# A change to a kernel

A Trainium2 kernel in raw Bass. Each change is traced through the code before it is run; then its result is given, and at the end why.

## The inputs

From the reference program:

~~~python
kernel_name = 'mk_rec_standalone_d1_rec_r8_2739f8'
_drawn_inputs = setup_inputs
def setup_inputs(seed: int=0):
    np.random.seed(seed)
    _w = jnp.asarray
    def _rec_inputs():
        import jax
        import jax.numpy as jnp
        _rk = jax.random.key(seed)
        r_diag_idx = jax.random.randint(jax.random.fold_in(_rk, 1), (2048, 32, 8), 0, 12500, jnp.int32)
        r_proc_idx = jax.random.randint(jax.random.fold_in(_rk, 2), (2048, 32, 8), 0, 12500, jnp.int32)
        return (r_diag_idx, r_proc_idx)
    r_diag_idx, r_proc_idx = _rec_inputs()
    def _L0_rec_setup():
        import jax, jax.numpy as jnp
        import numpy as np
        def _pool(embedding, idx):
            e = embedding[idx]
            return e.mean(axis=2).sum(axis=1)
        def _lstm(x, W_ih, W_hh, b_ih, b_hh):
            H = W_hh.shape[1]
            gx = x @ W_ih.T + (b_ih + b_hh)
            def step(carry, gx_t):
                h, c = carry
                gates = gx_t + h @ W_hh.T
                i, f, g, o = jnp.split(gates, 4)
                i, f, o = (jax.nn.sigmoid(i), jax.nn.sigmoid(f), jax.nn.sigmoid(o))
                g = jnp.tanh(g)
                c = f * c + i * g
                h = o * jnp.tanh(c)
                return ((h, c), h)
            h0 = jnp.zeros((H,), x.dtype)
            c0 = jnp.zeros((H,), x.dtype)
            _, hs = jax.lax.scan(step, (h0, c0), gx)
            return hs
        key = jax.random.key(seed)
        ks = jax.random.split(key, 12)
        T, A, B = (1024, 32, 8)
        V, D = (12500, 128)
        H1, H2, C = (512, 256, 100)
        s = 0.05
        return {'diag_idx': jax.random.randint(ks[0], (T, A, B), 0, V), 'proc_idx': jax.random.randint(ks[1], (T, A, B), 0, V), 'embedding': jax.random.normal(ks[2], (V, D), jnp.float32) * s, 'W_ih': jax.random.normal(ks[3], (4 * H1, 2 * D), jnp.float32) * s, 'W_hh': jax.random.normal(ks[4], (4 * H1, H1), jnp.float32) * s, 'b_ih': jax.random.normal(ks[5], (4 * H1,), jnp.float32) * s, 'b_hh': jax.random.normal(ks[6], (4 * H1,), jnp.float32) * s, 'W1': jax.random.normal(ks[7], (H2, H1), jnp.float32) * s, 'b1': jax.random.normal(ks[8], (H2,), jnp.float32) * s, 'W_out': jax.random.normal(ks[9], (C, H2), jnp.float32) * s, 'b_out': jax.random.normal(ks[10], (C,), jnp.float32) * s}
    _L0_rec_all = _L0_rec_setup()
    _L0_rec_in = {k: v for k, v in _L0_rec_all.items() if k in ('embedding', 'W_ih', 'W_hh', 'b_ih', 'b_hh', 'W1', 'b1', 'W_out', 'b_out')}
    del _L0_rec_all
    return {'r_diag_idx': r_diag_idx, 'r_proc_idx': r_proc_idx, 'L0_rec_embedding': _L0_rec_in['embedding'], 'L0_rec_W_ih': _L0_rec_in['W_ih'], 'L0_rec_W_hh': _L0_rec_in['W_hh'], 'L0_rec_b_ih': _L0_rec_in['b_ih'], 'L0_rec_b_hh': _L0_rec_in['b_hh'], 'L0_rec_W1': _L0_rec_in['W1'], 'L0_rec_b1': _L0_rec_in['b1'], 'L0_rec_W_out': _L0_rec_in['W_out'], 'L0_rec_b_out': _L0_rec_in['b_out']}
def setup_inputs(seed=0):
    import zlib
    import numpy as np
    out = dict(_drawn_inputs(seed))
    spreads = {}
    factors = {}
    for name, (base, spread) in spreads.items():
        noise = np.random.default_rng([zlib.crc32(name.encode()), seed]).standard_normal(out[name].shape)
        drawn = base * np.exp(spread * noise) if base else spread * noise
        out[name] = jnp.asarray(drawn.astype(out[name].dtype))
    for name, factor in factors.items():
        out[name] = (out[name] * factor).astype(out[name].dtype)
    return out
~~~

## The kernel

This version passes the check below.

~~~python
from contextlib import ExitStack
import concourse.bass as bass
from concourse import mybir
ALU = mybir.AluOpType
ACT = mybir.ActivationFunctionType
AX = mybir.AxisListType
F32 = mybir.dt.float32
BF16 = mybir.dt.bfloat16
I32 = mybir.dt.int32
I16 = mybir.dt.int16
P = 128
T = 2048
V, D = 12500, 128
POOLED = 256
MEAN_OVER = 8
HALVES = POOLED // P
ROWS = 2 * T
LO = 128
HI = -(-V // LO)
BLOCK = 128
BLOCKS = ROWS // BLOCK
UNIT = 8
UNITS = BLOCK // UNIT
CODE = LO + HI
TCHUNKS = 7
THI = HI // TCHUNKS
STAGED = 4
GXBUFS = 4
H = 512
G4 = 4 * H
KH = H // P
NJ = H // P
CH = 32
L = T // CH
WARM = 52
TOL = 2.0 ** -19
H2 = 256
C = 100
FIRST = L - WARM
WARM_BLOCKS = WARM // 2
HALF = UNITS // 2
FIRST_STEPS = 3
WARM_END = FIRST_STEPS + WARM_BLOCKS
SPLIT_AT = [[7 * (k // 2) + at[k % 2] for k in range(TCHUNKS)] for at in ((-2, 0), (1, 4), (6, 9))]
GIF, OUTG = (0, 0, 384), (1, 384, 128)
def lstm_kernel(nc, raw_idx, table, w_ih, w_hh, b_ih, b_hh, w1, b1, w_out, b_out, out):
    ctx = ExitStack()
    with ctx:
        def sb(name, shape, dt):
            return ctx.enter_context(nc.sbuf_tensor(name, shape, dt))
        def sem(name):
            return ctx.enter_context(nc.semaphore(name))
        tparts = sb("tparts", [P, 3 * HI * D], BF16)
        counts = sb("counts", [P, 2 * HI * BLOCK], BF16)
        codes = sb("codes", [P, 2 * UNIT * HALVES * CODE], BF16)
        whh = sb("whh", [P, KH * G4], F32)
        wih_sb = sb("wih", [P, 2 * G4], F32)
        bias3 = sb("bias3", [P, G4], BF16)
        raw = sb("raw", [P, 2, BLOCK * HALVES], I32)
        lo2 = sb("lo2", [P, BLOCK * HALVES, 2], I16)
        hi2 = sb("hi2", [P, BLOCK * HALVES, 2], I16)
        ramp = sb("ramp", [P, LO], I16)
        ramp32 = counts[:, 0:2 * LO].bitcast(I32)
        ident = sb("ident", [P, P], F32)
        shift = sb("shift", [P, P], F32)
        biassel = sb("biassel", [P, CH], BF16)
        ones = sb("ones", [P, P], F32)
        xparts = sb("xparts", [P, 2, 3 * D], F32)
        xT_new = sb("xT_new", [P, 2, BLOCK], F32)
        gx_new = sb("gx_new", [P, 2, 4 * P], F32)
        tparts_v = tparts[:, :].rearrange("p (h n d) -> p h n d", n=3, d=D)
        def parts(hi):
            return tparts[:, hi * 3 * D:(hi + 1) * 3 * D]
        def tpart(n, k):
            return tparts_v[:, k * THI:(k + 1) * THI, n, :]
        def cnt(buf):
            return counts[:, buf * HI * BLOCK:(buf + 1) * HI * BLOCK].rearrange("p (h r) -> p h r", r=BLOCK)
        UC = UNIT * HALVES
        def lo_codes(buf):
            at = buf * UC * CODE
            return codes[:, at:at + UC * LO].rearrange("p (c v) -> p c v", v=LO)
        def hi_codes(buf):
            at = buf * UC * CODE + UC * LO
            return codes[:, at:at + UC * HI].rearrange("p (c v) -> p c v", v=HI)
        SW = THI * D
        first_stage = counts[:, HI * BLOCK:HI * BLOCK + 2 * (TCHUNKS - STAGED) * SW].bitcast(F32)
        def stage(k):
            if k < TCHUNKS - STAGED:
                return first_stage[:, k * SW:(k + 1) * SW]
            k -= TCHUNKS - STAGED
            return whh[:, k * SW:(k + 1) * SW]
        def stage_v(k):
            return stage(k).rearrange("p (h d) -> p h d", d=D)
        bias = wih_sb[:, 0:G4]
        wih = wih_sb[:, :].rearrange("p (k n) -> p k n", k=2)
        hs = counts[:, 0:2 * KH * T].bitcast(F32).rearrange("p (k c l) -> p k c l", k=KH, c=CH)
        hs_flat = counts[:, 0:2 * KH * T].bitcast(F32).rearrange("p (k t) -> p k t", k=KH)
        rest = tparts[:, :].bitcast(F32)
        taken = [0]
        def carve(n):
            taken[0] += n
            return rest[:, taken[0] - n:taken[0]]
        def tile(name, n):
            return sb(name, [P, n], F32)[:, :]
        gc = tile("gc", 2 * P)
        sig_if = tile("sig_if", 2 * P)
        products = tile("products", 2 * P)
        tanh_g, c_now = gc[:, 0:P], gc[:, P:2 * P]
        tanh_c = products[:, 0:P]
        sig_o, h_now = (tile(name, P) for name in ("sig_o", "h_now"))
        hT = [tile(f"hT{i}", P) for i in range(2)]
        start = carve(2 * P)
        gx_old = carve(GXBUFS * 4 * P).rearrange("p (m n) -> p m n", m=GXBUFS)
        diff = carve(2 * P)
        sq = carve(2 * P)
        agree = carve(2 * P)
        agree_row = carve(1)
        redo = carve(1).bitcast(I32)
        w1_sb = carve(KH * H2).rearrange("p (k n) -> p k n", k=KH)
        wo_sb = carve(2 * C).rearrange("p (k n) -> p k n", k=2)
        b1_sb = carve(2)
        bo_sb = carve(C)
        h1 = [carve(2 * 512).rearrange("p (m n) -> p m n", m=2) for _ in range(2)]
        out_sb = carve(T // P * C).rearrange("p (n c) -> p n c", c=C)
        whh_v = whh[:, :].rearrange("p (k n) -> p k n", k=KH)
        ps = ctx.enter_context(nc.psum_tensor("ps", [P, 8, 512], F32))
        X_BANK = 4
        T_BANK = 6
        S_BANK = 7
        def xT_ps(par):
            return ps[:, T_BANK, par * BLOCK:(par + 1) * BLOCK]
        hT_ps = ps[:, T_BANK, 2 * P:3 * P]
        seam_ps = ps[:, T_BANK, 2 * P:4 * P]
        votes_ps = ps[0:1, S_BANK, 0:1]
        def early(par):
            return lambda rows, s: ps[rows, S_BANK, 0:3 * P] if s == 0 else ps[rows, X_BANK + par, 3 * P:4 * P]
        def later(par):
            return lambda rows, s: ps[rows, 2 * par + s, 0:(3 * P if s == 0 else P)]
        EVERY = slice(0, P)
        raw_in = [sem(f"raw_in{i}") for i in range(2)]
        decoded = sem("decoded")
        codes_ready = sem("codes_ready")
        counts_full = sem("counts_full")
        counts_out = sem("counts_out")
        x_full = sem("x_full")
        x_out = sem("x_out")
        x_half = sem("x_half")
        x_summed = sem("x_summed")
        xT_full = sem("xT_full")
        xT_out = sem("xT_out")
        gx_full = sem("gx_full")
        gx_out = sem("gx_out")
        gx_kept = [sem(f"gx_kept{i}") for i in range(2)]
        table_in = [sem(f"table_in{k}") for k in range(TCHUNKS)]
        tail_zero = sem("tail_zero")
        top_done, mid_done, low_done = sem("top_done"), sem("mid_done"), sem("low_done")
        rest1_done, rest2_done = sem("rest1_done"), sem("rest2_done")
        ones_set, ident_set, shift_set, biassel_set = (sem(x) for x in ("ones_set", "ident_set", "shift_set",
                                                                         "biassel_set"))
        ramp_ready = sem("ramp_ready")
        blank = sem("blank")
        whh_in, wih_in, bias_in, head_in = sem("whh_in"), sem("wih_in"), sem("bias_in"), sem("head_in")
        bias_zero = sem("bias_zero")
        biassel_zero = sem("biassel_zero")
        bias_split, bias_rest, bias3_zero = sem("bias_split"), sem("bias_rest"), sem("bias3_zero")
        warm_c_zero = sem("warm_c_zero")
        seam1 = sem("seam1")
        seam1_set = sem("seam1_set")
        seam2 = sem("seam2")
        compare = sem("compare")
        compare_step = sem("compare_step")
        agree_sum = sem("agree_sum")
        redo_set = sem("redo_set")
        restarted = sem("restarted")
        start_kept = sem("start_kept")
        h1_full = sem("h1_full")
        h1_ready = sem("h1_ready")
        y_full = sem("y_full")
        y_out = sem("y_out")
        stored = sem("stored")
        gx_dram = nc.dram_tensor("gx_dram", (L, P, 4 * P), F32, kind="Internal").ap()
        class Run:
            def __init__(self, name, keep):
                self.keep = keep
                self.x_in = [sem(f"{name}_x_in{i}") for i in range(GXBUFS)]
                self.full = [sem(f"{name}_full{s}") for s in range(2)]
                self.gates = self.full if keep else [sem(f"{name}_gates{s}") for s in range(2)]
                self.gif = sem(name + "_gif")
                self.tc = sem(name + "_tc")
                self.o = sem(name + "_o")
                self.terms = sem(name + "_terms")
                self.c = sem(name + "_c")
                self.h = sem(name + "_h")
                self.turned = sem(name + "_turned")
                self.hT = sem(name + "_hT")
                self.kept = sem(name + "_kept")
        warm = Run("warm", False)
        main = Run("main", True)
        again = Run("again", True)
        def redo_needed(eng, n):
            eng.wait_ge(redo_set, n + 1)
            return eng.If(eng.value_load(redo[0:1, 0:1], min_val=0, max_val=1) > 0)
        block = ctx.enter_context(nc.Block())
        @block.sync
        def _(sp):
            def load_raw(b, buf):
                sp.dma_start(raw[:, buf, :], raw_idx[b]).then_inc(raw_in[buf], 16)
            load_raw(0, 0)
            load_raw(1, 1)
            full = table[0:(HI - 1) * LO, :].rearrange("(h l) d -> l h d", l=LO)
            for k in range(TCHUNKS):
                if k == 1:
                    sp.wait_ge(bias_zero, 1)
                    for q in range(3):
                        sp.dma_start(bias[32 * q:32 * q + 1, :], b_ih).then_inc(bias_in, 16)
                        sp.dma_start(bias[32 * q + 1:32 * q + 2, :], b_hh).then_inc(bias_in, 16)
                if k < TCHUNKS - 1:
                    sp.dma_start(stage(k).rearrange("p (h d) -> p h d", d=D),
                                 full[:, k * THI:(k + 1) * THI, :]).then_inc(table_in[k], 16)
                else:
                    sp.dma_start(stage(k)[:, 0:(THI - 1) * D].rearrange("p (h d) -> p h d", d=D),
                                 full[:, k * THI:HI - 1, :]).then_inc(table_in[k], 16)
                    sp.wait_ge(tail_zero, 1)
                    sp.dma_start(stage(k)[0:V - (HI - 1) * LO, (THI - 1) * D:THI * D],
                                 table[(HI - 1) * LO:V, :]).then_inc(table_in[k], 16)
            def next_raw(b, buf):
                sp.wait_ge(decoded, 2 * b + 2)
                load_raw(b + 2, buf)
            def keep_gx(s, buf, step):
                sp.wait_ge(gx_out, 2 * s + 2)
                sp.dma_start(gx_dram[step], gx_new[:, buf, :]).then_inc(gx_kept[buf], 16)
            for b in range(3):
                next_raw(b, b % 2)
                if b == 1:
                    sp.wait_ge(low_done, TCHUNKS)
                    sp.dma_start(whh[:, :], w_hh).then_inc(whh_in, 16)
                    sp.wait_ge(bias_split, 3)
                    sp.dma_start(wih_sb[:, :], w_ih).then_inc(wih_in, 16)
            with sp.Fori(0, WARM_BLOCKS // 2) as i:
                for e in range(2):
                    next_raw(2 * i + e + 3, 1 - e)
                    for half in range(2):
                        s = 2 * (2 * i + e) + half
                        keep_gx(s, half, s + FIRST)
            for b in range(WARM_BLOCKS, BLOCKS):
                if b + 5 < BLOCKS:
                    next_raw(b + 3, (b + 3) % 2)
                for half in range(2):
                    keep_gx(2 * b + half, half, 2 * (b - WARM_BLOCKS) + half)
            def load_gx(r, step, m):
                sp.dma_start(gx_old[:, m, :], gx_dram[step]).then_inc(r.x_in[m], 16)
            def run(r, base):
                for m in range(GXBUFS):
                    load_gx(r, m, m)
                with sp.Fori(1, L // GXBUFS) as i:
                    for m in range(GXBUFS):
                        sp.wait_ge(r.full[1], base + GXBUFS * i + m - (GXBUFS - 1))
                        load_gx(r, GXBUFS * i + m, m)
            sp.wait_ge(x_full, BLOCKS)
            for buf in range(2):
                sp.wait_ge(gx_kept[buf], 16 * BLOCKS)
            run(main, 0)
            with redo_needed(sp, 0):
                run(again, 0)
                with redo_needed(sp, 1):
                    with sp.Fori(1, CH - 1) as n:
                        sp.wait_ge(again.full[1], n * L)
                        run(again, n * L)
                sp.nop()
            sp.wait_ge(x_full, BLOCKS)
            sp.dma_start(w1_sb, w1.rearrange("p (k n) -> p k n", k=KH)).then_inc(head_in, 16)
            sp.dma_start(wo_sb, w_out.rearrange("p (k n) -> p k n", k=2)).then_inc(head_in, 16)
            sp.dma_start(b1_sb, b1).then_inc(head_in, 16)
            sp.dma_start(bo_sb[0:1, :], b_out).then_inc(head_in, 16)
            out_v = out.rearrange("(n p) c -> p n c", p=P)
            for n in range(4):
                sp.wait_ge(y_out, 4 * n + 4)
                sp.dma_start(out_v[:, 4 * n:4 * n + 4, :], out_sb[:, 4 * n:4 * n + 4, :]).then_inc(stored, 16)
            sp.wait_ge(stored, 16 * 4)
        @block.tensor
        def _(pe):
            def histogram(b, u, first_block=False):
                lo, hi = lo_codes(u % 2), hi_codes(u % 2)
                pe.wait_ge(codes_ready, b * UNITS + u + 1)
                if not (first_block and u < 2):
                    pe.wait_ge(counts_out, b * UNITS + u - 1)
                for r in range(UNIT):
                    at = HI * (r % 4)
                    for half in range(HALVES):
                        col = r * HALVES + half
                        mm = nc.tensor.matmul(ps[:, 2 * (u % 2) + r // 4, at:at + HI], lo[:, col, :], hi[:, col, :],
                                              start=(half == 0), stop=(half == HALVES - 1))
                mm.then_inc(counts_full, 1)
            def pool_slice(b, par, u, of, table_waits=False):
                if u == 0:
                    pe.wait_ge(counts_out, b * UNITS + UNITS)
                c = cnt(par)
                for hi in range(HI * u // of, HI * (u + 1) // of):
                    if table_waits and (hi % THI == 0 or hi == HI * u // of):
                        pe.wait_ge(low_done, hi // THI + 1)
                    mm = nc.tensor.matmul(ps[:, X_BANK + par, 0:3 * D], c[:, hi, :], parts(hi),
                                          start=(hi == 0), stop=(hi == HI - 1))
                if u == of - 1:
                    mm.then_inc(x_full, 1)
            def quad(j):
                return slice(CH * j, CH * j + CH)
            def bias_part(place, seg):
                s, c0, n = seg
                for j in range(NJ):
                    nc.tensor.matmul(place(quad(j), s), biassel[:, :],
                                     bias3[:, j * 512 + c0:j * 512 + c0 + n], start=True, stop=False)
            def x_part(place, seg, x, ks=(0, 1)):
                s, c0, n = seg
                for k in ks:
                    for j in range(NJ):
                        mm = nc.tensor.matmul(place(quad(j), s), x[:, CH * k:CH * k + CH],
                                              wih[:, k, j * 512 + c0:j * 512 + c0 + n],
                                              start=False, stop=(k == 1))
                return mm
            def h_part(r, place, seg, par, ks=range(KH)):
                s, c0, n = seg
                for k in ks:
                    for j in range(NJ):
                        mm = nc.tensor.matmul(place(quad(j), s), hT[par][:, CH * k:CH * k + CH],
                                              whh_v[:, k, j * 512 + c0:j * 512 + c0 + n],
                                              start=(k == 0 and not r.keep), stop=(k == KH - 1))
                if KH - 1 in ks:
                    mm.then_inc(r.full[s], 1)
            def turn_h(r, s):
                pe.wait_ge(r.h, s + 1)
                nc.tensor.transpose(hT_ps, h_now, ident[:, :]).then_inc(r.turned, 1)
            def turn_x(b, par):
                pe.wait_ge(x_summed, b + 1)
                nc.tensor.transpose(xT_ps(par), xparts[:, par, 0:D], ident[:, :]).then_inc(xT_full, 1)
            def gx_gif(par, x, ks):
                if 0 in ks:
                    bias_part(early(par), GIF)
                mm = x_part(early(par), GIF, x, ks)
                if 1 in ks:
                    mm.then_inc(gx_full, 1)
            def gx_o(par, x):
                bias_part(early(par), OUTG)
                x_part(early(par), OUTG, x).then_inc(gx_full, 1)
            def x_of(par, half):
                return xT_new[:, par, half * 2 * CH:(half + 1) * 2 * CH]
            def beside(u, b, par, steps):
                v, half = u % HALF, u // HALF
                s, place = 2 * b + half, early(1 - par)
                if steps:
                    if v == 0:
                        pe.wait_ge(gx_out, 2 * s + 1)
                        pe.wait_ge(warm.hT, s + 1)
                        h_part(warm, place, GIF, half, (0, 1))
                    if v in (1, 2):
                        h_part(warm, place, GIF, half, (v + 1,))
                if v == 3:
                    if half == 0:
                        pe.wait_ge(x_out, b + 2)
                    elif not steps:
                        pe.wait_ge(gx_out, 2 * s)
                    gx_o(1 - par, x_of(par, half))
                if v == 4 and steps:
                    pe.wait_ge(gx_out, 2 * s + 2)
                    h_part(warm, place, OUTG, half)
                if v == 5:
                    if steps:
                        pe.wait_ge(warm.gif, s + 1)
                    else:
                        pe.wait_ge(gx_out, 2 * s + 1)
                    if half == 1:
                        pe.wait_ge(xT_out, b + 2)
                    gx_gif(1 - par, x_of(half ^ par, 1 - half), (0,))
                if v == 6:
                    gx_gif(1 - par, x_of(half ^ par, 1 - half), (1,))
            def body(b, par, table_waits=False, pool=True, turn=True, x=True, steps=True):
                for u in range(UNITS):
                    histogram(b, u, first_block=not pool)
                    if x and steps and u % HALF == HALF - 1:
                        turn_h(warm, 2 * (b - 3) + u // HALF)
                    if pool:
                        pool_slice(b - 1, 1 - par, u, UNITS, table_waits)
                    if x:
                        beside(u, b - 3, 1 - par, steps)
                    if turn and u == 2:
                        if not steps and b == WARM_END:
                            pe.wait_ge(seam1_set, 1)
                        turn_x(b - 2, par)
            body(0, 0, pool=False, turn=False, x=False)
            body(1, 1, table_waits=True, turn=False, x=False)
            body(2, 0, x=False)
            pe.wait_ge(bias_split, 3)
            pe.wait_ge(bias3_zero, 1)
            pe.wait_ge(biassel_set, 1)
            pe.wait_ge(wih_in, 16)
            pe.wait_ge(xT_out, 1)
            gx_gif(1, x_of(0, 0), (0, 1))
            pe.wait_ge(whh_in, 16)
            with pe.Fori(0, WARM_BLOCKS // 2) as i:
                for e in range(2):
                    body(2 * i + e + 3, 1 - e)
            def seam(done):
                nc.tensor.matmul(seam_ps[:, 0:P], shift[:, :], c_now, start=True, stop=True)
                nc.tensor.matmul(seam_ps[:, P:2 * P], h_now, shift[:, :], start=True, stop=True).then_inc(done, 1)
            pe.wait_ge(warm.hT, WARM + 1)
            pe.wait_ge(shift_set, 1)
            seam(seam1)
            for b in range(WARM_BLOCKS + 3, BLOCKS):
                body(b, b % 2, steps=False)
            def gx(s, seg):
                par = s // 2 % 2
                pe.wait_ge(gx_out, 2 * s - 1 if seg is GIF else 2 * s)
                if seg is GIF:
                    gx_gif(par, x_of(par, s % 2), (0, 1))
                else:
                    gx_o(1 - par, x_of(par, s % 2))
            s = 2 * (BLOCKS - 3)
            pool_slice(BLOCKS - 1, 1, 0, 2)
            turn_x(BLOCKS - 2, 0)
            pe.wait_ge(x_out, BLOCKS - 1)
            gx(s, OUTG)
            gx(s + 1, GIF)
            gx(s + 1, OUTG)
            pool_slice(BLOCKS - 1, 1, 1, 2)
            pe.wait_ge(xT_out, BLOCKS - 1)
            gx(s + 2, GIF)
            pe.wait_ge(x_out, BLOCKS)
            gx(s + 2, OUTG)
            gx(s + 3, GIF)
            turn_x(BLOCKS - 1, 1)
            gx(s + 3, OUTG)
            pe.wait_ge(xT_out, BLOCKS)
            for t in (s + 4, s + 5):
                gx(t, GIF)
                gx(t, OUTG)
            def gx_part(r, place, m, loads):
                pe.wait_ge(r.x_in[m], loads)
                for g, c0, n in (GIF, OUTG):
                    nc.tensor.matmul(place(EVERY, g), ident[:, :], gx_old[:, m, c0:c0 + n], start=True, stop=False)
            def step(r, s, q, loads):
                par = q % 2
                h_part(r, later(par), GIF, par)
                h_part(r, later(par), OUTG, par)
                if loads is not None:
                    gx_part(r, later(1 - par), (q + 1) % GXBUFS, loads)
                turn_h(r, s)
                pe.wait_ge(r.hT, s + 1)
            def run(r, base, turns, begin):
                gx_part(r, later(0), 0, turns + 16)
                begin()
                with pe.Fori(0, L // 4 - 1) as i:
                    for q in range(4):
                        step(r, base + 4 * i + q, q, turns + 16 * i + (32 if q == 3 else 16))
                for q in range(4):
                    step(r, base + L - 4 + q, q, turns + 4 * L if q < 3 else None)
            run(main, 0, 0, lambda: pe.wait_ge(seam1_set, 1))
            def vote(n):
                seam(seam2)
                pe.wait_ge(compare, n + 1)
                nc.tensor.matmul(votes_ps, agree_row, ones[:, 0:1], start=True, stop=True)\
                    .then_inc(agree_sum, 1)
            vote(0)
            pe.wait_ge(main.kept, L + 2)
            with redo_needed(pe, 0):
                pe.wait_ge(restarted, 1)
                run(again, 0, 0, lambda: None)
                vote(1)
                pe.wait_ge(again.kept, L + 2)
                with redo_needed(pe, 1):
                    with pe.Fori(1, CH - 1) as n:
                        seam(seam2)
                        pe.wait_ge(restarted, n + 1)
                        run(again, n * L, n * 4 * L, lambda: None)
                    pe.wait_ge(again.kept, (CH - 1) * L + 2)
                pe.nop()
            pe.wait_ge(head_in, 64)
            def hidden(n):
                for m in range(2):
                    q = 2 * n + m
                    if q >= 4:
                        pe.wait_ge(h1_ready, q - 3)
                    for k in range(KH):
                        mm = nc.tensor.matmul(ps[:, q % 4, :], w1_sb[:, k, m * P:(m + 1) * P],
                                              hs_flat[:, k, 512 * n:512 * n + 512],
                                              start=(k == 0), stop=(k == KH - 1))
                    mm.then_inc(h1_full, 1)
            def head(n):
                pe.wait_ge(h1_ready, 2 * n + 2)
                for t in range(4):
                    y = 4 * n + t
                    if y >= 2:
                        pe.wait_ge(y_out, y - 1)
                    o = ps[:, 4 + y % 2, 0:C]
                    nc.tensor.matmul(o, ones[0:1, :], bo_sb[0:1, :], start=True, stop=False)
                    for m in range(2):
                        mm = nc.tensor.matmul(o, h1[n % 2][:, m, P * t:P * t + P], wo_sb[:, m, :],
                                              start=False, stop=(m == 1))
                    mm.then_inc(y_full, 1)
            hidden(0)
            for n in range(4):
                if n < 3:
                    hidden(n + 1)
                head(n)
        @block.scalar
        def _(act):
            def split(part_n, k):
                if part_n == 0:
                    act.wait_ge(table_in[k], 32 if k == TCHUNKS - 1 else 16)
                else:
                    act.wait_ge((rest1_done, rest2_done)[part_n - 1], k + 1)
                nc.scalar.activation(tpart(part_n, k), stage_v(k), ACT.Copy)\
                    .then_inc((top_done, mid_done, low_done)[part_n], 1)
            def take_counts(b, par, g):
                act.wait_ge(counts_full, b * UNITS + g + 1)
                at = ps[:, 2 * (g % 2):2 * (g % 2) + 2, 0:4 * HI].rearrange("p b (r h) -> p h b r", h=HI)
                nc.scalar.activation(cnt(par)[:, :, g * UNIT:(g + 1) * UNIT].rearrange("p h (b r) -> p h b r", b=2),
                                     at, ACT.Copy).then_inc(counts_out, 1)
            def x_rows_out(b, par):
                act.wait_ge(x_full, b + 1)
                nc.scalar.activation(xparts[:, par, :], ps[:, X_BANK + par, 0:3 * D], ACT.Copy,
                                     scale=1.0 / MEAN_OVER).then_inc(x_out, 1)
            def x_turned_out(b, par):
                act.wait_ge(xT_full, b + 1)
                nc.scalar.activation(xT_new[:, par, :], xT_ps(par), ACT.Copy).then_inc(xT_out, 1)
            def gx_gif_out(s, buf, par, kept):
                if kept is not None:
                    act.wait_ge(gx_kept[buf], kept)
                act.wait_ge(gx_full, 2 * s + 1)
                nc.scalar.activation(gx_new[:, buf, 0:3 * P], early(par)(EVERY, 0), ACT.Copy).then_inc(gx_out, 1)
            def gx_o_out(s, buf, par):
                act.wait_ge(gx_full, 2 * s + 2)
                nc.scalar.activation(gx_new[:, buf, 3 * P:4 * P], early(par)(EVERY, 1), ACT.Copy).then_inc(gx_out, 1)
            def act_gif(r, s, place):
                act.wait_ge(r.gates[0], s + 1)
                nc.scalar.activation(sig_if, place(EVERY, 0)[:, P:3 * P], ACT.Sigmoid)
                nc.scalar.activation(tanh_g, place(EVERY, 0)[:, 0:P], ACT.Tanh).then_inc(r.gif, 1)
            def act_o(r, s, place):
                act.wait_ge(r.gates[1], s + 1)
                nc.scalar.activation(sig_o, place(EVERY, 1), ACT.Sigmoid).then_inc(r.o, 1)
            def act_c(r, s):
                act.wait_ge(r.c, s + 1)
                nc.scalar.activation(tanh_c, c_now, ACT.Tanh).then_inc(r.tc, 1)
            def body(b, par, turn=True, x=True, steps=True, splits=None):
                if turn:
                    x_rows_out(b - 2, par)
                for u in range(UNITS):
                    take_counts(b, par, u)
                    if splits is not None:
                        splits(b * UNITS + u)
                    if turn and u == 3:
                        x_turned_out(b - 2, par)
                    if x:
                        v, half = u % HALF, u // HALF
                        s = 2 * (b - 3) + half
                        if v == 3:
                            if steps:
                                act_gif(warm, s, early(par))
                            gx_o_out(s, half, par)
                        if steps and v == 4:
                            act_c(warm, s)
                        if steps and v == 5:
                            act_o(warm, s, early(par))
                        if v == 6:
                            first = half == 0 and b is FIRST_STEPS
                            gx_gif_out(s + 1, 1 - half, par, None if first else 16 * (b - 3 + half))
                        if v == 7:
                            if steps:
                                act.wait_ge(warm.turned, s + 1)
                                nc.scalar.activation(hT[1 - half], hT_ps, ACT.Copy).then_inc(warm.hT, 1)
            act.wait_ge(ones_set, 1)
            nc.scalar.activation(xparts[:, 0, 0:1], ones[:, 0:1], ACT.Sigmoid)
            nc.scalar.activation(hT[0], ones[:, :], ACT.Copy, scale=0.0).then_inc(warm.hT, 1)
            def split_biases():
                act.wait_ge(bias_in, 16 * 6)
                nc.scalar.activation(bias3[0:96, :], bias[0:96, :], ACT.Copy).then_inc(bias_split, 1)
                act.wait_ge(bias_rest, 1)
                nc.scalar.activation(bias3[32:64, :], bias[32:64, :], ACT.Copy)
                nc.scalar.activation(bias3[64:96, :], bias[64:96, :], ACT.Copy).then_inc(bias_split, 1)
                act.wait_ge(bias_rest, 2)
                nc.scalar.activation(bias3[64:96, :], bias[64:96, :], ACT.Copy).then_inc(bias_split, 1)
            def splits(unit):
                for k in range(TCHUNKS):
                    for part_n in range(3):
                        if unit == SPLIT_AT[part_n][k]:
                            split(part_n, k)
            split(0, 0)
            body(0, 0, turn=False, x=False, splits=splits)
            act.wait_ge(low_done, TCHUNKS - STAGED)
            body(1, 1, turn=False, x=False, splits=splits)
            split_biases()
            body(2, 0, x=False)
            gx_gif_out(0, 0, 1, None)
            body(FIRST_STEPS, 1)
            with act.Fori(0, WARM_BLOCKS // 2 - 1) as i:
                for e in range(2):
                    body(2 * i + e + 4, e)
            body(WARM_BLOCKS + 2, 0)
            for b in range(WARM_BLOCKS + 3, BLOCKS):
                body(b, b % 2, steps=False)
            def gx_out_of(s, seg):
                if seg is GIF:
                    gx_gif_out(s, s % 2, 0, 16 * (s // 2))
                else:
                    gx_o_out(s, s % 2, 1 - s // 2 % 2)
            s = 2 * (BLOCKS - 3)
            x_rows_out(BLOCKS - 2, 0)
            x_turned_out(BLOCKS - 2, 0)
            for t, seg in ((s, OUTG), (s + 1, GIF), (s + 1, OUTG)):
                gx_out_of(t, seg)
            x_rows_out(BLOCKS - 1, 1)
            for t, seg in ((s + 2, GIF), (s + 2, OUTG), (s + 3, GIF)):
                gx_out_of(t, seg)
            x_turned_out(BLOCKS - 1, 1)
            for t, seg in ((s + 3, OUTG), (s + 4, GIF), (s + 4, OUTG), (s + 5, GIF), (s + 5, OUTG)):
                gx_out_of(t, seg)
            def run(r, base):
                with act.Fori(0, L // 2) as i:
                    for par in range(2):
                        s = base + 2 * i + par
                        act_gif(r, s, later(par))
                        act_o(r, s, later(par))
                        act_c(r, s)
            run(main, 0)
            with redo_needed(act, 0):
                run(again, 0)
                with redo_needed(act, 1):
                    with act.Fori(1, CH - 1) as n:
                        run(again, n * L)
                act.nop()
            act.wait_ge(head_in, 64)
            for n in range(4):
                if n >= 2:
                    act.wait_ge(y_full, 4 * (n - 1))
                for m in range(2):
                    q = 2 * n + m
                    act.wait_ge(h1_full, q + 1)
                    nc.scalar.activation(h1[n % 2][:, m, :], ps[:, q % 4, :], ACT.Relu,
                                         bias=b1_sb[:, m:m + 1]).then_inc(h1_ready, 1)
        @block.vector
        def _(dve):
            nc.vector.memset(biassel[:, :], 0.0).then_inc(biassel_zero, 1)
            dve.wait_ge(biassel_zero, 1)
            for q in range(3):
                last = nc.vector.memset(biassel[32 * q:32 * q + 2, :], 1.0)
            last.then_inc(biassel_set, 1)
            dve.wait_ge(ramp_ready, 1)
            nc.vector.tensor_copy(ramp[:, :], ramp32).then_inc(ramp_ready, 1)
            dve.wait_ge(ramp_ready, 2)
            def decode(b, buf):
                dve.wait_ge(raw_in[buf], 16 * b + 16)
                low16 = raw[:, buf, :].bitcast(I16).rearrange("p (c e) -> p c e", e=2)[:, :, 0:1]\
                    .to_broadcast([P, BLOCK * HALVES, 2])
                nc.vector.tensor_scalar(lo2[:, :, :], low16, LO - 1, None, ALU.bitwise_and).then_inc(decoded, 1)
                nc.vector.tensor_scalar(hi2[:, :, :], low16, 7, None, ALU.logical_shift_right).then_inc(decoded, 1)
            def one_hot(codes_v, n, pairs, u):
                c = pairs[:, UC * u:UC * u + UC, :].unsqueeze(2).to_broadcast([P, UC, n // 2, 2])
                r = ramp[:, 0:n].rearrange("p (v e) -> p v e", e=2).unsqueeze(1).to_broadcast([P, UC, n // 2, 2])
                return nc.vector.tensor_tensor(codes_v.rearrange("p c (v e) -> p c v e", e=2), c, r, ALU.is_equal)
            def add_gx(r, s, par, buf, seg):
                g, c0, n = seg
                dve.wait_ge(r.full[g], s + 1)
                at = early(par)(EVERY, g)
                nc.vector.tensor_tensor(at, at, gx_new[:, buf, c0:c0 + n], ALU.add).then_inc(r.gates[g], 1)
            def dve_c(r, s):
                dve.wait_ge(r.gif, s + 1)
                nc.vector.tensor_tensor(products, sig_if, gc, ALU.mult).then_inc(r.terms, 1)
                dve.wait_ge(r.terms, s + 1)
                nc.vector.tensor_tensor(c_now, products[:, 0:P], products[:, P:2 * P], ALU.add).then_inc(r.c, 1)
            def dve_h(r, s):
                dve.wait_ge(r.o, s + 1)
                dve.wait_ge(r.tc, s + 1)
                nc.vector.tensor_tensor(h_now, sig_o, tanh_c, ALU.mult).then_inc(r.h, 1)
            def dve_hT(r, s, par):
                if r.keep:
                    dve.wait_ge(r.kept, s + 1)
                dve.wait_ge(r.turned, s + 1)
                nc.vector.tensor_copy(hT[1 - par], hT_ps).then_inc(r.hT, 1)
            def body(b, buf, turn, steps=True, first=False):
                if not first:
                    dve.wait_ge(codes_ready, b * UNITS)
                decode(turn, buf)
                dve.wait_ge(decoded, 2 * b + 2)
                for u in range(UNITS):
                    if not (first and u < 2):
                        dve.wait_ge(counts_full, b * UNITS + u - 1)
                    one_hot(lo_codes(u % 2), LO, lo2, u)
                    one_hot(hi_codes(u % 2), HI, hi2, u).then_inc(codes_ready, 1)
                    if steps:
                        s = 2 * (b - 3) + u // HALF
                        if u % HALF == 4:
                            add_gx(warm, s, buf, u // HALF, GIF)
                        if u % HALF == 5:
                            dve_c(warm, s)
                        if u % HALF == 6:
                            add_gx(warm, s, buf, u // HALF, OUTG)
                        if u % HALF == 7:
                            dve_h(warm, s)
            nc.vector.memset(c_now, 0.0).then_inc(warm_c_zero, 1)
            nc.vector.memset(bias3[96:128, :], 0.0).then_inc(bias3_zero, 1)
            body(0, 0, 0, steps=False, first=True)
            body(1, 1, 0, steps=False)
            body(2, 0, 1, steps=False)
            dve.wait_ge(warm_c_zero, 1)
            with dve.Fori(0, WARM_BLOCKS // 2) as i:
                for e in range(2):
                    body(2 * i + e + 3, 1 - e, i + 1 + e)
            def from_seam(done):
                nc.vector.tensor_copy(c_now, seam_ps[:, 0:P])
                nc.vector.tensor_copy(hT[0], seam_ps[:, P:2 * P]).then_inc(done, 1)
            dve.wait_ge(seam1, 1)
            from_seam(seam1_set)
            for b in range(WARM_BLOCKS + 3, BLOCKS):
                body(b, b % 2, b // 2, steps=False)
            def run(r, base):
                with dve.Fori(0, L // 2) as i:
                    for par in range(2):
                        s = base + 2 * i + par
                        dve_c(r, s)
                        dve_h(r, s)
                        dve_hT(r, s, par)
            def keep_start(done, n):
                dve.wait_ge(done, n)
                nc.vector.tensor_copy(start[:, 0:P], c_now)
                nc.vector.tensor_copy(start[:, P:2 * P], hT[0]).then_inc(start_kept, 1)
                dve.wait_ge(start_kept, n)
            def vote(n):
                dve.wait_ge(seam2, n + 1)
                nc.vector.tensor_tensor(diff, seam_ps, start, ALU.subtract).then_inc(compare_step, 1)
                dve.wait_ge(compare_step, 3 * n + 1)
                nc.vector.tensor_tensor(sq, diff, diff, ALU.mult).then_inc(compare_step, 1)
                dve.wait_ge(compare_step, 3 * n + 2)
                nc.vector.tensor_scalar(agree, sq, TOL * TOL, None, ALU.is_le).then_inc(compare_step, 1)
                dve.wait_ge(compare_step, 3 * n + 3)
                nc.vector.tensor_reduce(agree_row, agree, AX.X, ALU.add).then_inc(compare, 1)
                dve.wait_ge(agree_sum, n + 1)
                nc.vector.tensor_scalar(redo[0:1, :], votes_ps, float(2 * P * P), None, ALU.is_lt)\
                    .then_inc(redo_set, 1)
            dve.wait_ge(x_full, BLOCKS)
            keep_start(seam1_set, 1)
            run(main, 0)
            vote(0)
            with redo_needed(dve, 0):
                dve.wait_ge(main.kept, L + 2)
                from_seam(restarted)
                keep_start(restarted, 1)
                run(again, 0)
                vote(1)
                with redo_needed(dve, 1):
                    with dve.Fori(1, CH - 1) as n:
                        dve.wait_ge(again.kept, n * L + 2)
                        dve.wait_ge(seam2, n + 2)
                        from_seam(restarted)
                        run(again, n * L)
                dve.nop()
            for y in range(T // P):
                dve.wait_ge(y_full, y + 1)
                nc.vector.tensor_copy(out_sb[:, y, :], ps[:, 4 + y % 2, 0:C]).then_inc(y_out, 1)
        @block.gpsimd
        def _(pool):
            nc.gpsimd.iota(ramp32, pattern=[[1, LO]], base=0, channel_multiplier=0).then_inc(ramp_ready, 1)
            nc.gpsimd.memset(bias, 0.0).then_inc(bias_zero, 1)
            nc.gpsimd.memset(stage(TCHUNKS - 1)[:, (THI - 1) * D:THI * D], 0.0).then_inc(tail_zero, 1)
            nc.gpsimd.memset(ident[:, :], 0.0).then_inc(blank, 1)
            nc.gpsimd.memset(shift[:, :], 0.0).then_inc(blank, 1)
            nc.gpsimd.memset(ones[:, :], 1.0).then_inc(ones_set, 1)
            pool.wait_ge(blank, 2)
            nc.gpsimd.affine_select(out=ident[:, :], in_=ident[:, :], compare_op=ALU.not_equal, fill=1.0,
                                    base=0, pattern=[[-1, P]], channel_multiplier=1).then_inc(ident_set, 1)
            nc.gpsimd.affine_select(out=shift[:, :], in_=shift[:, :], compare_op=ALU.not_equal, fill=1.0,
                                    base=1, pattern=[[-1, P]], channel_multiplier=1).then_inc(blank, 1)
            pool.wait_ge(blank, 3)
            nc.gpsimd.memset(shift[:, :].rearrange("p (j c) -> p j c", c=CH)[:, :, 0:1], 0.0).then_inc(shift_set, 1)
            def rest(n, k, wait, done):
                pool.wait_ge(wait, k + 1)
                nc.gpsimd.tensor_tensor(stage_v(k), stage_v(k), tpart(n, k), ALU.subtract).then_inc(done, 1)
            for step in range(TCHUNKS + 1):
                if step < TCHUNKS:
                    rest(0, step, top_done, rest1_done)
                if step >= 1:
                    rest(1, step - 1, mid_done, rest2_done)
            for part_n, rows in enumerate((slice(0, 96), slice(64, 96))):
                pool.wait_ge(bias_split, part_n + 1)
                nc.gpsimd.tensor_tensor(bias[rows, :], bias[rows, :], bias3[rows, :], ALU.subtract).then_inc(bias_rest, 1)
            def sum_parts(b, par):
                pool.wait_ge(x_out, b + 1)
                top, mid, low = (xparts[:, par, n * D:(n + 1) * D] for n in range(3))
                nc.gpsimd.tensor_tensor(mid, mid, low, ALU.add).then_inc(x_half, 1)
                pool.wait_ge(x_half, b + 1)
                nc.gpsimd.tensor_tensor(top, top, mid, ALU.add).then_inc(x_summed, 1)
            with pool.Fori(0, BLOCKS // 2) as i:
                for par in range(2):
                    sum_parts(2 * i + par, par)
            def keep(r, l, par):
                if r.keep:
                    nc.gpsimd.tensor_copy(hs[:, :, :, bass.ds(l, 1)],
                                          hT[1 - par].rearrange("p (k c) -> p k c", k=KH).unsqueeze(3))\
                        .then_inc(r.kept, 1)
            def keep_last(r, l, par):
                if r.keep:
                    h = hT[1 - par].rearrange("p (k c) -> p k c", k=KH).unsqueeze(3)
                    one = ones[:, :].rearrange("p (k c) -> p k c", k=KH).unsqueeze(3)
                    nc.gpsimd.tensor_tensor(hs[:, :, :, l:l + 1], h, one, ALU.mult).then_inc(r.kept, 1)
            def run(r, base):
                with pool.Fori(0, L // 2 - 1) as i:
                    for par in range(2):
                        pool.wait_ge(r.hT, base + 2 * i + par + 1)
                        keep(r, 2 * i + par, par)
                for par in range(2):
                    pool.wait_ge(r.hT, base + L - 1 + par)
                    keep_last(r, L - 2 + par, par)
            pool.sem_inc(main.kept, 2)
            run(main, 0)
            with redo_needed(pool, 0):
                pool.sem_inc(again.kept, 2)
                run(again, 0)
                with redo_needed(pool, 1):
                    with pool.Fori(1, CH - 1) as n:
                        run(again, n * L)
                pool.nop()
def kernel(r_diag_idx, r_proc_idx, L0_rec_embedding, L0_rec_W_ih, L0_rec_W_hh, L0_rec_b_ih, L0_rec_b_hh,
           L0_rec_W1, L0_rec_b1, L0_rec_W_out, L0_rec_b_out):
    import numpy as np
    import concourse.bacc as bacc
    from concourse.bass_utils import run_bass_kernel_spmd
    def a(x):
        return np.asarray(x)
    idx = np.stack([a(r_diag_idx), a(r_proc_idx)]).reshape(2, CH, BLOCKS, 2, HALVES, P)
    idx = np.roll(idx.transpose(2, 5, 3, 0, 1, 4), -(FIRST // 2), axis=0)
    order = [2, 0, 1, 3]
    def gates(w):
        return w.reshape(4, NJ, P, -1)[order].transpose(1, 0, 2, 3).reshape(G4, -1)
    def tall(w):
        n = w.shape[0]
        return w.reshape(n, -1, P).transpose(2, 1, 0).reshape(P, -1)
    arrays = {
        "raw_idx": idx.reshape(BLOCKS, P, BLOCK * HALVES),
        "table": a(L0_rec_embedding),
        "w_ih": tall(gates(a(L0_rec_W_ih))),
        "w_hh": tall(gates(a(L0_rec_W_hh))),
        "b_ih": gates(a(L0_rec_b_ih)).reshape(1, G4),
        "b_hh": gates(a(L0_rec_b_hh)).reshape(1, G4),
        "w1": tall(a(L0_rec_W1)),
        "b1": a(L0_rec_b1).reshape(2, P).T,
        "w_out": tall(a(L0_rec_W_out)),
        "b_out": a(L0_rec_b_out).reshape(1, C),
    }
    arrays = {name: np.ascontiguousarray(x) for name, x in arrays.items()}
    nc = bacc.Bacc("TRN2", target_bir_lowering=False, num_devices=1)
    args = [nc.dram_tensor(name, x.shape, mybir.dt.from_np(x.dtype), kind="ExternalInput").ap()
            for name, x in arrays.items()]
    out = nc.dram_tensor("out", (T, C), F32, kind="ExternalOutput").ap()
    lstm_kernel(nc, *args, out)
    got = run_bass_kernel_spmd(nc, [arrays], core_ids=[0])
    return got.results[0]["out"]
~~~

## The check

Each version is built for the chip and then run in the instruction-level simulator with its race detector on. The run must end, and the outputs must be finite and agree with the reference within bounds. A version can fail by a data race, a semaphore race, a deadlock, NaN or inf, wrong values, a read of memory that it has not written, or a refusal by the build. The simulator fills memory that was never written with NaN and refuses most reads of bytes that still belong to an earlier tile.

## Change 1, to the kernel above

~~~diff
--- before.py
+++ after.py
@@ -42,6 +42,7 @@
 FIRST_STEPS = 3
 WARM_END = FIRST_STEPS + WARM_BLOCKS
 SPLIT_AT = [[7 * (k // 2) + at[k % 2] for k in range(TCHUNKS)] for at in ((-2, 0), (1, 4), (6, 9))]
+BIAS_AT = [28, 31, 32, 35]
 GIF, OUTG = (0, 0, 384), (1, 384, 128)
 def lstm_kernel(nc, raw_idx, table, w_ih, w_hh, b_ih, b_hh, w1, b1, w_out, b_out, out):
     ctx = ExitStack()
@@ -234,7 +235,7 @@
                 if b == 1:
                     sp.wait_ge(low_done, TCHUNKS)
                     sp.dma_start(whh[:, :], w_hh).then_inc(whh_in, 16)
-                    sp.wait_ge(bias_split, 3)
+                    sp.wait_ge(bias_split, 4)
                     sp.dma_start(wih_sb[:, :], w_ih).then_inc(wih_in, 16)
             with sp.Fori(0, WARM_BLOCKS // 2) as i:
                 for e in range(2):
@@ -388,7 +389,7 @@
             body(0, 0, pool=False, turn=False, x=False)
             body(1, 1, table_waits=True, turn=False, x=False)
             body(2, 0, x=False)
-            pe.wait_ge(bias_split, 3)
+            pe.wait_ge(bias_split, 4)
             pe.wait_ge(bias3_zero, 1)
             pe.wait_ge(biassel_set, 1)
             pe.wait_ge(wih_in, 16)
@@ -569,25 +570,25 @@
             act.wait_ge(ones_set, 1)
             nc.scalar.activation(xparts[:, 0, 0:1], ones[:, 0:1], ACT.Sigmoid)
             nc.scalar.activation(hT[0], ones[:, :], ACT.Copy, scale=0.0).then_inc(warm.hT, 1)
-            def split_biases():
-                act.wait_ge(bias_in, 16 * 6)
-                nc.scalar.activation(bias3[0:96, :], bias[0:96, :], ACT.Copy).then_inc(bias_split, 1)
-                act.wait_ge(bias_rest, 1)
-                nc.scalar.activation(bias3[32:64, :], bias[32:64, :], ACT.Copy)
-                nc.scalar.activation(bias3[64:96, :], bias[64:96, :], ACT.Copy).then_inc(bias_split, 1)
-                act.wait_ge(bias_rest, 2)
-                nc.scalar.activation(bias3[64:96, :], bias[64:96, :], ACT.Copy).then_inc(bias_split, 1)
+            def split_bias(n):
+                rows = (slice(0, 96), slice(32, 64), slice(64, 96), slice(64, 96))[n]
+                if n == 0:
+                    act.wait_ge(bias_in, 16 * 6)
+                else:
+                    act.wait_ge(bias_rest, 1 if n < 3 else 2)
+                nc.scalar.activation(bias3[rows, :], bias[rows, :], ACT.Copy).then_inc(bias_split, 1)
             def splits(unit):
                 for k in range(TCHUNKS):
                     for part_n in range(3):
                         if unit == SPLIT_AT[part_n][k]:
                             split(part_n, k)
+                if unit in BIAS_AT:
+                    split_bias(BIAS_AT.index(unit))
             split(0, 0)
             body(0, 0, turn=False, x=False, splits=splits)
             act.wait_ge(low_done, TCHUNKS - STAGED)
             body(1, 1, turn=False, x=False, splits=splits)
-            split_biases()
-            body(2, 0, x=False)
+            body(2, 0, x=False, splits=splits)
             gx_gif_out(0, 0, 1, None)
             body(FIRST_STEPS, 1)
             with act.Fori(0, WARM_BLOCKS // 2 - 1) as i:
@@ -778,7 +779,7 @@
                 if step >= 1:
                     rest(1, step - 1, mid_done, rest2_done)
             for part_n, rows in enumerate((slice(0, 96), slice(64, 96))):
-                pool.wait_ge(bias_split, part_n + 1)
+                pool.wait_ge(bias_split, (1, 3)[part_n])
                 nc.gpsimd.tensor_tensor(bias[rows, :], bias[rows, :], bias3[rows, :], ALU.subtract).then_inc(bias_rest, 1)
             def sum_parts(b, par):
                 pool.wait_ge(x_out, b + 1)
@@ -786,6 +787,7 @@
                 nc.gpsimd.tensor_tensor(mid, mid, low, ALU.add).then_inc(x_half, 1)
                 pool.wait_ge(x_half, b + 1)
                 nc.gpsimd.tensor_tensor(top, top, mid, ALU.add).then_inc(x_summed, 1)
+            pool.wait_ge(bias_rest, 2)
             with pool.Fori(0, BLOCKS // 2) as i:
                 for par in range(2):
                     sum_parts(2 * i + par, par)
~~~

### Trace

1. The diff, in order.
 - `BIAS_AT = [28, 31, 32, 35]`: new module constant, ACT unit numbers.
 - SP: the wait before the `w_ih` load into `wih_sb` goes from `bias_split` 3 to 4.
 - PE: the wait after `body(2, ...)` goes from `bias_split` 3 to 4.
 - ACT: `split_biases()` becomes `split_bias(n)`, four copies `bias` → `bias3`, each incrementing `bias_split`. It is called from `splits(unit)`, and `body(2, 0, x=False)` now receives `splits`.
 - Pool: the second bias subtraction waits for `bias_split` 3 instead of 2.
 - Pool: `pool.wait_ge(bias_rest, 2)` is added before the `sum_parts` loop.

2. Are all four pieces called, once each and in order? `splits(b * UNITS + u)` has UNITS = 16, so body(0) covers units 0–15, body(1) 16–31 and body(2) 32–47. Unit 28 gives n=0, 31 gives n=1, 32 gives n=2, 35 gives n=3. Body(0) hits none of these. SPLIT_AT works out as part 0: -2, 0, 5, 7, 12, 14, 19; part 1: 1, 4, 8, 11, 15, 18, 22; part 2: 6, 9, 13, 16, 20, 23, 27. The last table split is at 27, so body(2) repeats none of them. `bias_split` therefore ends at exactly 4.

3. Values by hand. The DMAs place b_ih and b_hh in rows 0/1, 32/33 and 64/65.
 - n=0 (after `bias_in` 96): bias3[0:96] = top part, split=1.
 - Pool, after 1: bias[0:96] -= bias3[0:96], rest=1.
 - n=1 (rest 1): bias3[32:64] = middle part, split=2.
 - n=2 (rest 1): bias3[64:96] = middle part, split=3.
 - Pool, after 3: bias[64:96] -= bias3[64:96], rest=2.
 - n=3 (rest 2): bias3[64:96] = low part, split=4.

 This is the same arithmetic as the removed function. The tuple index `(1, 3)[part_n]` matches the added increment on the rows 32:64 copy; had it stayed at 2, the second subtraction could have run before n=2.

4. Races on `bias` and `bias3`. Could n=1 overwrite bias3[32:64] while Pool's first subtraction reads it? `act.wait_ge(bias_rest, 1 if n < 3 else 2)` orders them, since Pool increments on completion. Could n=2 meet that read in rows 64:96? It has the same wait for 1. n=3 writes bias3[64:96], which Pool's second subtraction reads, and waits for 2. Pool's second write to bias[64:96] must follow n=2's read: `bias_split` 3 includes n=2's increment. Every write on one side thus has a completion wait on the other.

5. Semaphore order. `bias_split` is raised by ACT only. n=1 and n=2 have no wait on each other's completion, but ScalarE's queue is strict FIFO as the Trainium skill's PSUM page states. Furthermore, no wait asks for 2: Pool asks for 1 and 3, SP and PE for 4. Reaching 3 takes all of the first three increments, since n=3 cannot run until Pool has passed its wait for 3. `bias_rest` is raised by Pool only, and its second increment depends on split 3, which depends on rest 1. No wait has an ambiguous contributor.

6. The `w_ih` DMA overwrites `wih_sb`, whose first 2048 columns are `bias`. The last reader is n=3, and 4 is reached when it completes. Pool's last write precedes n=3 through rest 2. The DMA is ordered after everything. PE reads bias3 in `bias_part` only after `bias_split` 4, `bias3_zero` and `biassel_set`, so it sees the finished low part.

7. Does SP's later wait starve anybody? In `for b in range(3)`, b=0 loads raw 2 and b=1 loads raw 3 before the waits. The wait for 4 now needs ACT unit 35, inside body(2). DVE body(2) decodes with turn 1, buffer 0, `raw_in[0]` ≥ 32, which is raw 2, already issued. Body(3) needs raw 3, also issued before the wait. Raw 4, for body(4), comes after it. Units 32–35 need nothing that SP still holds back; `whh_in` and `wih_in` are awaited by PE only after body(2).

8. Does ACT at unit 31 wait in a circle? It needs rest 1. Pool must first leave its `rest` loop, whose last waits are `top_done` 7 (unit 19) and `mid_done` 7 (unit 22), both before 31. It then needs split 1, raised at unit 28. Pool depends on nothing from PE there. Closed by earlier ACT units.

9. Body(2), with the added Pool wait, is the tightest place. ACT begins with `x_rows_out(0, 0)`, needing `x_full` 1, from PE's pool_slice in body(1). Those slices need `low_done` 7 (unit 27) and `counts_out` 16, and PE's body(1) histograms need `counts_out` only up to 30; ACT reaches 32 when unit 31's take_counts is issued, before n=1's wait.
 - ACT unit 32: take_counts, then n=2, split=3.
 - Pool: second subtraction, rest=2, passes `pool.wait_ge(bias_rest, 2)`, then sum_parts(0) with `x_out` 1 present, `x_summed` 1.
 - PE at u=2: `turn_x(0, 0)` needs `x_summed` 1, now obtainable.
 - PE u=3: histogram brings `counts_full` 36; ACT take_counts of unit 35 passes, n=3 waits for rest 2, already raised before `x_summed`.
 - ACT then `x_turned_out(0, 0)` needs `xT_full` 1, from PE u=2.

 Had n=2 been placed after unit 34, PE's turn_x would have blocked on Pool while Pool waited for split 3. With 32 it precedes the transpose, and ACT needs only histogram 0 of body(2) to get there. No cycle.

10. Which orders did removing the block before body(2) drop? It held ACT until rest 2, so x_out 1 implied Pool was done with the bias. Pool's bias operands (`wih_sb`, `bias3`) and sum_parts' operands (`xparts`) are separate tensors, and the new Pool wait restores the order outright. ACT's body(2) count writes go to buffer 0, whose reader pool_slice(0) is covered by `act.wait_ge(x_full, b + 1)`. `first_stage` in buffer 1 is still guarded by `act.wait_ge(low_done, TCHUNKS - STAGED)` before body(1).

11. Legality: row slices 0:96, 32:64 and 64:96 all occur in the removed code with the same dtypes on ACT, and Pool's operands are unchanged. No memory is added. PSUM is untouched by the bias copies. bias3[96:128] is still zeroed by DVE.

12. Weighing: no fault stands. The riskiest point is the interleaving in body(2), where n=2 and n=3 straddle PE's `turn_x`; it is closed by n=2 sitting at unit 32, whose take_counts precedes PE's wait for `x_summed`. The riskiest access is the `w_ih` load over `bias`, closed by `sp.wait_ge(bias_split, 4)`. The expectation is that the version will pass.

Verdict before the run: it passes the check (chance of passing: 94 in 100).

### Result

The version passed the check.

## Why change 1 passed

A near version failed with a data race:

~~~text
RaceCondition: Serialization hazard (Pool instruction with Q7 core 0 reading SBUF partitions 64-79 then Pool instruction with Q7 core 4 reading SBUF partitions 64-79): the earlier instruction is Pool instruction #30 and engine Pool is only synchronized with Pool instructions through #29 when the current instruction issues; two Q7 cores both reading, or both writing, the same 16 SBUF partitions at the same time can corrupt data and hang the Pool engine (seen on trn2 hardware). Make the Pool engine wait for the earlier instruction's completion before it issues the current one.
Earlier instruction:
[cut]
~~~

From that version to this one:

~~~diff
--- before.py
+++ after.py
@@ -788,4 +788,5 @@
                 pool.wait_ge(x_half, b + 1)
                 nc.gpsimd.tensor_tensor(top, top, mid, ALU.add).then_inc(x_summed, 1)
+            pool.wait_ge(bias_rest, 2)
             with pool.Fori(0, BLOCKS // 2) as i:
                 for par in range(2):
~~~

The weak point is Pool's hand-over from the second bias subtraction to the first `sum_parts`. The subtraction on `slice(64, 96)` starts at partition 64, so Q7 core 0 reads 64-79. `xparts[:, par, ...]` starts at 0, so core 4 reads 64-79. These are different tensors, yet the partitions are the same. The message states the rule: two cores both reading the same 16 partitions need the earlier completion awaited before the later instruction issues.

Before the change, `split_biases()` made ACT pass `act.wait_ge(bias_rest, 2)` before `body(2, 0, x=False)`, so `x_out` 1, which `sum_parts` awaits, implied that the subtraction was complete. Now `x_rows_out(0, 0)` opens body(2), ahead of n=2 at unit 32 and n=3 at unit 35, so `x_out` 1 no longer implies it. The near version lacks only `pool.wait_ge(bias_rest, 2)`, and its message shows core 0 then core 4 on 64-79. No other Pool instruction in the code has operands that start at partition 64, so the earlier instruction is this subtraction; the next Pool instruction in program order is the first add in `sum_parts`, whose operands start at 0. The added line waits for the subtraction's own completion increment. It closes no cycle: n=2 needs only the first histogram of body(2), which PE issues before `turn_x` waits for `x_summed`.

On a chip. No chip run of this version is shown, and a pass in the simulator leaves that open.

The trace in hindsight. Step 10 decided it: it listed the order lost with the removed block, `x_out` 1 implying that the bias work was done, and quoted the wait that restores it. Its reason stopped short, because it called the operands "separate tensors" and did not see that cores 0 and 4 meet on partitions 64-79, so it did not show that the wait is required. Step 12 likewise left this pair out when it named the riskiest point and access. Step 9 correctly showed that the wait cannot deadlock with n=2 at unit 32; the clean run agrees for this schedule. Its variant with n=2 after unit 34 was not run.

To carry over. When a block that waited for a Pool instruction is spread out, check whether the next Pool instruction, with a different start partition, still waits for that completion, even if the two touch different tensors.
